# A change to a kernel

A Trainium2 kernel in raw Bass. Each change is traced through the code before it is run; then its result is given, and at the end why.

## The inputs

The reference program's inputs, by name, type and shape:

~~~text
x: float32 [16, 1024, 128]
adj: int32 [16, 1024, 1024]
L0_gnn_kernel_1: float32 [128, 256]
L0_gnn_bias_1: float32 [256]
L0_gnn_gamma_1: float32 [256]
L0_gnn_beta_1: float32 [256]
L0_gnn_kernel_2: float32 [256, 128]
L0_gnn_bias_2: float32 [128]
L0_gnn_gamma_2: float32 [128]
L0_gnn_beta_2: float32 [128]
L1_gnn_W: float32 [128, 128]
L1_gnn_a: float32 [256]
L2_gnn_a_0: float32 [128, 1]
L2_gnn_a_1: float32 [128, 1]
L2_gnn_a_2: float32 [128, 1]
L2_gnn_a_3: float32 [128, 1]
L3_gnn_W: float32 [128, 128]
L3_gnn_a: float32 [256, 1]
~~~

## The kernel

This version passes the check below. Parts that the changes do not touch are left out, as marked.

~~~python
import numpy as np
import concourse.bass as bass
from concourse import mybir
from contextlib import ExitStack
def gnn_stack_kernel(nc, x_in, adj, k1, b1, g1, be1, k2, b2, g2, be2,
                     w_l1, a_l1, a2_0, a2_1, a2_2, a2_3, w_l3, a_l3, out):
    fp32, i32 = mybir.dt.float32, mybir.dt.int32
    fp16, bf16, u8 = mybir.dt.float16, mybir.dt.bfloat16, mybir.dt.uint8
    ALU = mybir.AluOpType
    ACT = mybir.ActivationFunctionType
    AXX = mybir.AxisListType.X
    P = 128
    B, N, D = x_in.shape
    T = N // P
    C0 = k1.shape[1]
    O2 = C0 // P
    HALF = 512
    CH = N // HALF
    NT = B * T
    LN_EPS, BN_EPS, SLOPE = 1e-5, 1e-3, 0.2
# ... lines 21 to 28 left out
    with ctx:
# ... lines 30 to 74 left out
        with nc.allow_non_contiguous_dma("small weight vectors"), nc.Block() as block:
            @block.sync
            def _(sp):
                for dst, src in loads0:
                    sp.dma_start(dst, src).then_inc(weights_in, 16)
# ... lines 80 to 105 left out
        RSCALE = 1024.0
# ... lines 107 to 111 left out
        with ExitStack() as a_ctx:
# ... lines 113 to 132 left out
            with nc.Block() as block:
# ... lines 134 to 152 left out
                def _(dve):
                    def head(b, par, c):
# ... lines 155 to 163 left out
                        if c == 3:
                            dve.wait_ge(a_rstd, b + 1)
                            for t in range(T):
                                nc.vector.tensor_scalar(xa[:, t, :], xa[:, t, :], mv_a[:, t, 0:1], rs_a[:, t:t + 1],
                                                        ALU.subtract, ALU.mult)
# ... lines 169 to 175 left out
                        if c == T - 1:
                            nc.vector.tensor_tensor(x0[:, par, :, P:2 * P], xa[:, :, :], x0[:, par, :, 0:P],
                                                    ALU.subtract).then_inc(a_h, 1)
# ... lines 179 to 269 left out
        with ExitStack() as m_ctx:
# ... lines 271 to 277 left out
            with nc.Block() as block:
# ... lines 279 to 303 left out
                def _(dve):
                    nc.vector.tensor_scalar(eg[:, :], g_acc[:, :], 1.0 / (B * N), None, ALU.mult).then_inc(m_eg, 1)
# ... lines 306 to 308 left out
                    nc.vector.tensor_tensor(cov[:, :], eg[:, 0:P], ps[:, 1, 0:P], ALU.subtract).then_inc(m_cov, 1)
# ... lines 310 to 321 left out
                    nc.vector.tensor_tensor(shift1[:, :], b1_sb[:, :], mean1[:, :], ALU.subtract)
# ... lines 323 to 336 left out
        with ExitStack() as b_ctx:
            def sbb(name, shape, dt=fp32):
                return sb(name, shape, dt, b_ctx)
            whT_b = sbb("whT_b", [P, 2, N])
            mask_b = sbb("mask_b", [P, 2, T, N], bf16)
# ... lines 342 to 344 left out
            pT_b = sbb("pT_b", [P, 2, N])
# ... lines 346 to 354 left out
            with nc.Block() as block:
# ... lines 356 to 378 left out
                def _(dve):
                    def graph(b, par, fresh):
# ... lines 381 to 396 left out
                        nc.vector.tensor_tensor(row_lo[:, par, :, :], row[:, :, :], row_hi[:, par, :, :], ALU.subtract).then_inc(b_lo, 1)
# ... lines 398 to 412 left out
                def _(act):
# ... lines 414 to 426 left out
                    def people(b, par, k, fresh):
# ... lines 428 to 431 left out
                        nc.scalar.activation(pT_b[:, par, :], psP[par], ACT.Identity, bias=b2_sb[:, 0:1],
                                             scale=1.0 / RSCALE).then_inc(b_pT, 1)
# ... lines 434 to 491 left out
        with nc.allow_non_contiguous_dma("small weight vectors"), nc.Block() as block:
            @block.sync
            def _(sp):
                for dst, src in loads1:
                    sp.dma_start(dst, src).then_inc(weights_in, 16)
# ... lines 497 to 521 left out
        STEEP = 2.0 ** 64
        TINY = 1e-37
        PW = P + 1
        XW = 2 * PW
        MR = 4
        with ExitStack() as c_ctx:
            def sbc(name, shape, dt=fp32):
                return sb(name, shape, dt, c_ctx)
            def csem(name):
                return stage_sem(name)
            cases = ("A", "C")
            mask_A = sbc("mask_A", [P, 2, T, N], bf16)
            mask_C = sbc("mask_C", [P, 2, T, N], bf16)
# ... lines 535 to 542 stand in the diff
            hN, hT = sbc("hN", [P, T, P]), sbc("hT_c", [P, N])
            s_row = {x: sbc(f"s_row_{x}", [P, N]) for x in cases}
            fac = {x: sbc(f"fac_{x}", [P, 2, T, XW], fp16) for x in cases}
            prod = sbc("prod", [P, 2, T, PW])
            hV = sbc("hV", [P, T, PW])
            hTB, ahB = sbc("hTB", [P, N]), sbc("ahB", [P, N])
            g_hi, g_lo, ag_hi, ag_lo = (sbc(n, [P, N], fp16) for n in ("g_hi", "g_lo", "ag_hi", "ag_lo"))
            up_part = sbc("up_part", [P, 2, XW])
            agg = sbc("agg", [P, T, XW])
# ... lines 552 to 557 stand in the diff
            te, us = sbc("te", [P, T]), sbc("us", [P, T])
            arg = sbc("arg", [P, 4, T])
            steep_t = {x: sbc(f"steep_t_{x}", [P, T]) for x in cases}
            ex = {x: sbc(f"ex_{x}", [P, 4, T]) for x in cases}
            rec = sbc("rec", [P, T])
            recB = sbc("recB", [P, T])
            v2 = sbc("v2", [P, 2, 2])
            pen_id = sbc("pen_id", [P, P], bf16)
            a_row, a_top = sbc("a_row", [1, P]), sbc("a_top", [1, 1])
            wsq, wsum = sbc("wsq", [P, P]), sbc("wsum", [P, 2])
            shiftB, a2_use, w_fine = sbc("shiftB", [P, 1]), sbc("a2_use", [P, 1]), sbc("w_fine", [P, 1])
            w_use = sbc("w_use", [P, 2, P])
            mv_2, sc_2, sh_2, vr_2, rs_2 = sbc("mv_2", [P, 2]), sbc("sc_2", [P, 1]), sbc("sh_2", [P, 1]), sbc("vr_2", [P, 1]), sbc("rs_2", [P, 1])
# ... lines 571 to 577 stand in the diff
            for n in ("q_in", "x_in", "q", "qT_made", "x1"):
# ... lines 579 to 588 stand in the diff
                return ps[:, bank:bank + 2, :]
            P_SLOTS = [half(4).rearrange("p a b -> p (a b)"), half(6).rearrange("p a b -> p (a b)")]
            Q_SLOTS = [half(0), half(2)]
            Q_FLAT = Q_SLOTS[0].rearrange("p a b -> p (a b)")
            with nc.Block() as block:
# ... lines 594 to 605 left out
                def _(dve):
# ... lines 607 to 618 left out
                    nc.vector.tensor_scalar(pen_id[:, :], ident[:, :], PEN, None, ALU.mult)
                    nc.vector.memset(log_x[:, :], LOG_X)
                    nc.vector.memset(hV[:, :, :], 1.0)
# ... lines 622 to 646 left out
                    nc.vector.tensor_tensor(sh_2[:, :], be2_sb[:, :], sh_2[:, :], ALU.subtract)
            with nc.Block() as block:
                @block.sync
                def _(sp):
                    def load_mask(x, ring_x, slots, used, b, j):
                        if not (isinstance(b, int) and b == 0 and j < slots):
                            sp.wait_ge(used, b * T + j - slots + 1)
                        sp.dma_start(ring_x[:, j % slots, :], maskT_dram[bass.ds(b, 1), :, j, :].rearrange("a p n -> (a p) n")) \
                            .then_inc(S[x, "ring"][j % slots], 16)
                    def load_q(b):
                        if not (isinstance(b, int) and b == 0):
                            sp.wait_ge(S["A", "qT_made"], b)
                        sp.dma_start(qT[:, :], pTf_dram[bass.ds(b, 1)].rearrange("a p n -> (a p) n")).then_inc(S["A", "q_in"], 16)
                    def run(i, hasC, hasB, hasA, next_q):
                        if hasA:
                            if not isinstance(i, int) or i > 0:
# ... lines 663 to 682 stand in the diff
                            load_q(i + 1)
                        if hasA:
                            for j in range(MR, T):
                                load_mask("A", ring["A"], MR, S["A", "mask"], i, j)
                        if hasB:
                            for j in range(MR, T):
                                load_mask("C", ring["C"], MR, S["C", "mask"], i - 1, j)
# ... lines 690 to 699 left out
                def _(pool):
                    def rstd(x, b):
                        pool.wait_ge(S[x, "var"], b + 1)
                        pool.tensor_tensor(rs_c[x][:, :], rs_c[x][:, :], mhalf[:, :], ALU.pow).then_inc(S[x, "rstd"], 1)
                    def run(i, hasC, hasB, hasA):
                        if hasB:
                            rstd("B", i - 1)
                        if hasA:
                            rstd("A", i)
                        if hasB:
                            rstd("C", i - 1)
# ... lines 711 to 716 left out
                def _(dve):
                    def norm(x, b, src):
                        dve.drain()
                        for t in range(T):
                            nc.vector.bn_stats(st_c[x][:, t, :], src[:, t, :])
                        dve.drain()
                        for t in range(T):
# ... lines 724 to 738 stand in the diff
                    def exponents(x, b, slot):
                        dve.wait_ge(S[x, "cols_made"], b + 1)
                        nc.vector.tensor_copy(cols[:, :, :].rearrange("p t k -> p (t k)"), P_SLOTS[slot][:, 0:2 * T]).then_inc(S[x, "cols"], 1)
                        dve.drain()
                        nc.vector.tensor_scalar(steep_t[x][:, :], cols[:, :, 0], STEEP, None, ALU.mult)
                        nc.vector.tensor_scalar(te[:, :], cols[:, :, 0], top[:, 0:1], None, ALU.subtract)
                        nc.vector.tensor_scalar(us[:, :], cols[:, :, 1], top[:, 0:1], 1.0 - SLOPE, ALU.add, ALU.mult)
                        dve.drain()
                        nc.vector.tensor_scalar(arg[:, 0, :], te[:, :], LOG_X, None, ALU.add)
                        nc.vector.tensor_scalar(arg[:, 1, :], te[:, :], SLOPE, LOG_X, ALU.mult, ALU.add)
                        nc.vector.tensor_scalar(arg[:, 2, :], us[:, :], 0.0, None, ALU.min)
                        nc.vector.tensor_scalar(arg[:, 3, :], us[:, :], -1.0, 0.0, ALU.mult, ALU.min).then_inc(S[x, "args"], 1)
                    def factors(x, b, slot):
                        dve.wait_ge(S[x, "exp"], b + 1)
                        dve.wait_ge(S[x, "wh_made"], b + 1)
                        wh = slot.rearrange("p (t d) -> p t d", t=T)
                        for k in range(2):
                            e = ex[x][:, k, :].unsqueeze(2)
                            nc.vector.tensor_copy(prod[:, k, :, P:PW], e)
                            last = nc.vector.tensor_tensor(prod[:, k, :, 0:P], wh, e.to_broadcast([P, T, P]), ALU.mult)
                            last.then_inc(S[x, "prod"], 1)
                    def low(x, b, k):
                        dve.wait_ge(S[x, "hi"], 2 * b + k + 1)
                        nc.vector.tensor_tensor(fac[x][:, k, :, PW:XW], prod[:, k, :, :], fac[x][:, k, :, 0:PW],
                                                ALU.subtract).then_inc(S[x, "fac"], 1)
                    def make_pos(x, b, j):
                        dve.wait_ge(S[x, "ring"][j % MR], (b * (T // MR) + j // MR + 1) * 16)
                        dve.wait_ge(S[x, "ind"], b * T + j + 1)
                        nc.vector.tensor_tensor(masks[x][:, 0, j, :], masks[x][:, 0, j, :], ring[x][:, j % MR, :],
                                                ALU.min).then_inc(S[x, "pos"], 1)
                    def make_neg(x, b, j):
                        dve.wait_ge(S[x, "pos"], b * T + j + 1)
                        nc.vector.tensor_tensor(masks[x][:, 1, j, :], ring[x][:, j % MR, :], masks[x][:, 0, j, :],
                                                ALU.subtract).then_inc(S[x, "mask"], 1)
                    def gather(x, b, c, q):
                        dve.wait_ge(S[x, "up"], b * T + c + 1)
                        nc.vector.scalar_tensor_tensor(agg[:, c, :], Q_SLOTS[q][:, 1, 0:XW], ex[x][:, 3, c:c + 1], up_part[:, c % 2, :],
                                                       ALU.mult, ALU.add).then_inc(S[x, "agg"], 1)
                    def quotients():
                        dve.drain()
                        nc.vector.tensor_tensor(quo[:, :, :], agg[:, :, 0:PW], agg[:, :, PW:XW], ALU.add)
                        dve.drain()
                        nc.vector.tensor_scalar(rec[:, :].unsqueeze(2), quo[:, :, P:PW], TINY, None, ALU.max)
                        dve.drain()
# ... lines 783 to 792 stand in the diff
                                                       ALU.mult).then_inc(S["B", "wts"], 1)
                    def run(i, hasC, hasB, hasA):
                        if hasA:
                            dve.drain()
                            dve.wait_ge(S["A", "q_in"], i * 16 + 16)
                            nc.vector.tensor_scalar(qT[:, :], qT[:, :], sc_2[:, 0:1], sh_2[:, 0:1], ALU.mult, ALU.add).then_inc(S["A", "q"], 1)
                        if hasB:
                            norm("B", i - 1, xB)
# ... lines 801 to 807 stand in the diff
                            dve.wait_ge(S["A", "x_in"], i * 16 + 16)
                            dve.wait_ge(S["A", "qT_made"], i + 1)
                            nc.vector.tensor_tensor(xA[:, :, :], xA[:, :, :], P_SLOTS[1].rearrange("p (t d) -> p t d", t=T),
                                                    ALU.add).then_inc(S["A", "x1"], 1)
                            norm("A", i, xA)
# ... lines 813 to 824 stand in the diff
                            dve.wait_ge(S["B", "hi"], i)
                            nc.vector.tensor_tensor(g_lo[:, :], hTB[:, :], g_hi[:, :], ALU.subtract)
                            dve.wait_ge(S["B", "ahi"], i)
# ... lines 828 to 846 stand in the diff
                            dve.drain()
# ... lines 848 to 859 stand in the diff
                            dve.wait_ge(S["C", "neg_exp"], i - 1)
                            nc.vector.scalar_tensor_tensor(xC[:, :, :], agg[:, :, P:2 * P], -1.0, xC[:, :, :], ALU.add,
# ... lines 862 to 879 stand in the diff
                        if hasB:
                            weights(i - 1, 6)
                        if hasA:
                            make_pos("A", i, 2)
# ... lines 884 to 886 left out
                        if hasB and (not isinstance(i, int) or i > 1):
                            dve.wait_ge(S["C", "out"], (i - 1) * 16)
                        for c in range(T):
                            if hasA and c + 2 < T:
                                if c + 3 < T:
                                    make_pos("A", i, c + 3)
                                make_neg("A", i, c + 2)
                            if hasB:
                                dve.wait_ge(S["B", "tile"], (i - 1) * T + c + 1)
# ... lines 896 to 899 left out
                                last = nc.vector.scalar_tensor_tensor(xC[:, c, :], Q_SLOTS[c % 2][:, 0, 0:P], recB[:, c:c + 1], xB[:, c, :],
# ... lines 901 to 903 left out
                            nc.vector.tensor_tensor(rec_top[:, 1, :], rec_top[:, 1, :], recB[:, :], ALU.max)
                        if hasB:
                            norm("C", i - 1, xC)
# ... lines 907 to 925 stand in the diff
                                if c + 1 < T:
                                    make_pos("C", i - 1, c + 1)
                                make_neg("C", i - 1, c)
                        if hasA:
                            quotients()
                            nc.vector.tensor_tensor(rec_top[:, 0, :], rec_top[:, 0, :], rec[:, :], ALU.max)
                            for c in range(T):
                                last = nc.vector.scalar_tensor_tensor(xB[:, c, :], quo[:, c, 0:P], rec[:, c:c + 1], xA[:, c, :],
# ... lines 934 to 942 left out
                def _(act):
                    def up(x, b, c, q, before):
                        act.wait_ge(S[x, "tile"], b * T + c + 1)
                        if c >= 2:
                            act.wait_ge(S[x, "agg"], b * T + c - 1)
# ... lines 948 to 953 stand in the diff
                    def keep_s(x, b, slot):
                        act.wait_ge(S[x, "s_made"], b + 1)
                        if not (isinstance(b, int) and b == 0):
                            act.wait_ge(S[x, "ind"], b * T)
                        nc.scalar.copy(s_row[x][:, :], P_SLOTS[slot]).then_inc(S[x, "s_row"], 1)
                    def indicate(x, b, j):
                        if j == 0 and not (isinstance(b, int) and b == 0):
                            act.wait_ge(S[x, "tile"], b * T)
                        if j == 0:
                            act.wait_ge(S[x, "s_row"], b + 1)
                            if x == "C":
                                act.wait_ge(S["B", "tile"], (b + 1) * T)
                        nc.scalar.activation(masks[x][:, 0, j, :], s_row[x][:, :], ACT.Relu, bias=steep_t[x][:, j:j + 1],
                                             scale=STEEP).then_inc(S[x, "ind"], 1)
                    def exps(x, b):
                        act.wait_ge(S[x, "args"], b + 1)
                        nc.scalar.activation(ex[x][:, :, :], arg[:, :, :], ACT.Exp).then_inc(S[x, "exp"], 1)
                    def high(x, b, k):
                        act.wait_ge(S[x, "prod"], 2 * b + k + 1)
                        nc.scalar.copy(fac[x][:, k, :, 0:PW], prod[:, k, :, :]).then_inc(S[x, "hi"], 1)
                    def score_exps(b, j):
                        act.wait_ge(S["B", "gram"], b * T + j + 1)
                        if j >= 2 or not (isinstance(b, int) and b == 0):
                            act.wait_ge(S["B", "wts"], b * T + j - 1)
                        nc.scalar.activation(lk[:, j % 2, :], P_SLOTS[j % 2], ACT.Exp, scale=1.0 - SLOPE)
                        nc.scalar.activation(wts[:, j, :], P_SLOTS[j % 2], ACT.Exp, bias=shiftB[:, 0:1],
                                             scale=SLOPE).then_inc(S["B", "exps"], 1)
                    def run(i, hasC, hasB, hasA):
# ... lines 982 to 987 stand in the diff
                                act.wait_ge(S["B", "hT"], i)
                                nc.scalar.copy(g_hi[:, :], hTB[:, :]).then_inc(S["B", "hi"], 1)
                                nc.scalar.mul(ahB[:, :], hTB[:, :], a2_use[:, 0:1]).then_inc(S["B", "ah"], 1)
                                act.wait_ge(S["B", "ah"], i)
                                nc.scalar.copy(ag_hi[:, :], ahB[:, :]).then_inc(S["B", "ahi"], 1)
                            if c == 4 and hasA:
                                relu_hT("A", i, 1)
                            if c == 5 and hasA:
                                keep_s("A", i, 0)
                        if hasA:
                            exps("A", i)
# ... lines 999 to 1002 left out
                        if hasC:
# ... lines 1004 to 1007 left out
                        if hasA:
                            high("A", i, 0)
                        if hasB:
                            score_exps(i - 1, 3)
                        if hasA:
                            high("A", i, 1)
                        if hasB:
                            score_exps(i - 1, 4)
                        if hasA:
                            indicate("A", i, 0)
                        if hasB:
                            score_exps(i - 1, 5)
                        if hasA:
                            indicate("A", i, 1)
                        if hasB:
                            score_exps(i - 1, 6)
                        if hasA:
                            indicate("A", i, 2)
                        if hasB:
                            score_exps(i - 1, 7)
                        if hasA:
                            for j in range(3, T):
                                indicate("A", i, j)
# ... lines 1031 to 1045 stand in the diff
                    run(0, False, False, True)
                    run(1, False, True, True)
                    with act.Fori(2, B) as i:
                        run(i, True, True, True)
# ... lines 1050 to 1052 left out
                def _(pe):
# ... lines 1054 to 1069 left out
                    def turn_h(x, b, src, slot, used):
                        take(free_p, slot, S[x, used], b + 1)
                        pe.wait_ge(S[x, "h"], b + 1)
                        for t in range(T):
                            last = nc.tensor.transpose(P_SLOTS[slot][:, t * P:t * P + P], src[:, t, 0:P], ident[:, :])
                        last.then_inc(S[x, "hT_made"], 1)
                    def project(x, b):
                        l = 0 if x == "A" else 1
                        take(free_p, 0, S[x, "s_row"], b + 1)
                        pe.wait_ge(S[x, "hT"], b + 1)
                        for c in range(CH):
                            last = nc.tensor.matmul(P_SLOTS[0][:, c * HALF:(c + 1) * HALF], v_rep[:, 2 * l, :],
                                                    hT[:, c * HALF:(c + 1) * HALF], start=True, stop=True)
                        last.then_inc(S[x, "s_made"], 1)
                        take(free_p, 1, S[x, "top"], b + 1)
                        for c in range(CH):
                            last = nc.tensor.matmul(P_SLOTS[1][:, c * HALF:(c + 1) * HALF], v_rep[:, 2 * l + 1, :],
                                                    hT[:, c * HALF:(c + 1) * HALF], start=True, stop=True)
                        last.then_inc(S[x, "t_made"], 1)
                    def columns(x, b):
                        l = 0 if x == "A" else 1
                        take(free_p, 0, S[x, "cols"], b + 1)
                        for t in range(T):
                            last = nc.tensor.matmul(P_SLOTS[0][:, 2 * t:2 * t + 2], hT[:, t * P:t * P + P], v2[:, l, :],
                                                    start=True, stop=True)
                        last.then_inc(S[x, "cols_made"], 1)
                    def values(x, b):
# ... lines 1097 to 1100 left out
                        slot = Q_FLAT if x == "A" else P_SLOTS[1]
                        for t in range(T):
                            last = nc.tensor.matmul(slot[:, t * P:t * P + P], hT[:, t * P:t * P + P], w_use[:, cases.index(x), :],
                                                    start=True, stop=True)
                        last.then_inc(S[x, "wh_made"], 1)
                    def gram(b, j):
                        take(free_p, j % 2, S["B", "exps"], b * T + j + 1)
                        if j == 0:
                            pe.wait_ge(S["B", "lo"], b + 1)
                        pe.wait_ge(S["B", "off"], b * T + j + 1)
                        for c in range(CH):
                            cs = slice(c * HALF, (c + 1) * HALF)
                            js = slice(j * P, j * P + P)
# ... lines 1114 to 1120 stand in the diff
                        for j in range(T):
                            if c == 0:
                                pe.wait_ge(S["B", "wts"], b * T + j + 1)
                            last = nc.tensor.matmul(Q_SLOTS[q][:, 0, 0:PW], wts[:, j, c * P:c * P + P], hV[:, j, :],
                                                    start=(j == 0), stop=(j == T - 1))
                        last.then_inc(S["B", "tile"], 1)
                    def run(i, hasC, hasB, hasA):
# ... lines 1128 to 1134 stand in the diff
                                    last = nc.tensor.transpose(P_SLOTS[1][:, t * P:t * P + P], qT[:, t * P:t * P + P], ident[:, :])
                                last.then_inc(S["A", "qT_made"], 1)
                            if c == 2 and hasB:
                                turn_h("B", i - 1, hV, 0, "hT")
                            if c == 4 and hasA:
                                turn_h("A", i, hN, 1, "hT")
                            if c == 5 and hasA:
                                project("A", i)
                            if c == 6 and hasA:
                                columns("A", i)
                        if hasB:
                            gram(i - 1, 0)
                        if hasA:
                            values("A", i)
                        if hasB:
                            for j in range(1, T):
                                gram(i - 1, j)
                            for c in range(T):
                                weigh(i - 1, c, c % 2)
# ... lines 1154 to 1166 stand in the diff
                        free_p[1] = (S["C", "prod"], 2 * i)
                        free_q[0] = (S["A", "agg"], (i + 1) * T - 1)
                        free_q[1] = (S["A", "agg"], (i + 1) * T)
                    run(0, False, False, True)
# ... lines 1171 to 1185 left out
        with nc.Block() as block:
            @block.vector
            def _(dve):
                nc.vector.tensor_tensor(apart[:, :], sq_all[:, :], deg_all[:, :], ALU.subtract)
# ... lines 1190 to 1217 left out
        adj_i = asb("adj_i", [P, N], i32)
        val, msk, sco, pro, tmp = (asb(n, [P, N]) for n in ("val", "msk", "sco", "pro", "tmp"))
# ... lines 1220 to 1228 left out
        w_all = asb("w_all", [P, T, N])
        RK = asb("RK", [P, T, P])
        pT = asb("pT", [P, N])
        hT, Vn, Tb = asb("hT", [P, N]), asb("Vn", [P, T, P]), asb("Tb", [P, N])
# ... lines 1233 to 1235 left out
        ah = asb("ah", [P, 4, P])
# ... lines 1237 to 1242 left out
        def any_norm_dve(dve, count):
# ... lines 1244 to 1251 left out
            for t in range(T):
                nc.vector.tensor_scalar(cen[:, t, :], xg[:, t, :], lmv[:, t, 0:1], lrs[:, t:t + 1], ALU.subtract, ALU.mult)
            dve.drain()
            nc.vector.tensor_scalar(hg[:, :, :], cen[:, :, :], 0.0, None, ALU.max).then_inc(h_ready, 1)
        with nc.allow_non_contiguous_dma("column blocks of adj"), nc.Block() as block:
# ... lines 1257 to 1283 left out
            def _(dve):
                with dve.If(dve.value_load(redo[0:1, 0:1]) != 0):
                    with dve.Fori(0, B) as b:
                        dve.wait_ge(x_loaded, b * 16 + 16)
                        any_norm_dve(dve, b + 1)
                        with dve.Fori(0, T) as t:
# ... lines 1290 to 1297 left out
                            nc.vector.tensor_scalar(sco[:, :], msk[:, :], 1.0, NEG_SOFT, ALU.subtract, ALU.mult)
# ... lines 1299 to 1317 left out
            def _(act):
                with act.If(act.value_load(redo[0:1, 0:1]) != 0):
                    with act.Fori(0, B) as b:
                        with act.Fori(0, T) as t:
                            n = b * T + t
                            act.wait_ge(logits_ready, n + 1)
                            nc.scalar.activation(pro[:, :], sco[:, :], ACT.Exp, bias=nmax[:, 0:1],
# ... lines 1325 to 1356 left out
        with nc.Block() as block:
# ... lines 1358 to 1379 left out
            def _(dve):
                with dve.If(dve.value_load(redo[0:1, 0:1]) != 0):
# ... lines 1382 to 1387 left out
                    with dve.Fori(0, B) as b:
                        with dve.Fori(0, T) as t:
# ... lines 1390 to 1392 left out
                            for o in range(O2):
                                nc.vector.tensor_scalar(yn[:, o, :], yT[:, o, :], mv1[:, o, 0:1], sc1[:, o:o + 1],
                                                        ALU.subtract, ALU.mult)
# ... lines 1396 to 1436 left out
        (var2, rstd2, g_loaded, q_ready, qT_made, var3, rstd3, hn_ready, hT_made, hT_ready, proj_made, V_ready,
         row_loaded, row_real, score_made, score_ready, score_used, lg_ready, ex_ready, at_ready, atT_made, atT_ready,
         o_made, neg_ready, elu_exp, tile_done, x_saved, ah_ready) = (asem(n) for n in (
            "var2", "rstd2", "g_loaded", "q_ready", "qT_made", "var3", "rstd3", "hn_ready", "hT_made", "hT_ready", "proj_made",
# ... lines 1441 to 1443 left out
        with nc.Block() as block:
# ... lines 1445 to 1471 left out
            def norm_dve(dve, count):
# ... lines 1473 to 1480 left out
                for t in range(T):
                    nc.vector.tensor_scalar(cen[:, t, :], xg[:, t, :], lmv[:, t, 0:1], lrs[:, t:t + 1],
                                            ALU.subtract, ALU.mult)
# ... lines 1484 to 1486 left out
            def _(dve):
                with dve.If(dve.value_load(redo[0:1, 0:1]) != 0):
# ... lines 1489 to 1493 left out
                    with dve.Fori(0, B) as b:
                        dve.drain()
                        dve.wait_ge(g_loaded, b * 32 + 32)
                        nc.vector.tensor_scalar(pT[:, :], pT[:, :], mv2[:, 0, 0:1], sc2[:, 0:1], ALU.subtract, ALU.mult)
# ... lines 1498 to 1565 left out
            def _(act):
                with act.If(act.value_load(redo[0:1, 0:1]) != 0):
                    with act.Fori(0, B) as b:
                        for layer in range(LAYERS):
                            m = b * LAYERS + layer
                            act.wait_ge(hT_made, m + 1)
                            nc.scalar.copy(hT[:, :], pair(0)).then_inc(hT_ready, 1)
# ... lines 1573 to 1602 left out
            def _(pe):
                with pe.If(pe.value_load(redo[0:1, 0:1]) != 0):
                    with pe.Fori(0, B) as b:
# ... lines 1606 to 1609 left out
                        for layer in range(LAYERS):
# ... lines 1611 to 1614 left out
                            last.then_inc(hT_made, 1)
# ... lines 1616 to 1662 left out
~~~

## The check

Each version is built for the chip and then run in the instruction-level simulator with its race detector on. The run must end, and the outputs must be finite and agree with the reference within bounds. A version can fail by a data race, a semaphore race, a deadlock, NaN or inf, wrong values, a read of memory that it has not written, or a refusal by the build. The simulator fills memory that was never written with NaN and refuses most reads of bytes that still belong to an earlier tile. The race detector takes semaphore waits and drains, with what follows from them, as order. Queue order serves between TensorE's matmuls and transposes, except in the row-tile case below; on another engine it does not order a compute instruction's write after an earlier compute instruction's read, whatever the distance. It also counts as data races, when nothing orders them, two engines on one PSUM bank and 32-partition quadrant, reads included; two matmuls from different row tiles of one tiling mode into one bank and quadrant; and two Pool instructions in which different Q7 cores both read or both write the same 16 partitions, the cores being counted from each operand's start partition. A wait on an engine's compute instruction covers its earlier compute instructions. Most reads of SBUF or PSUM bytes last written under another tensor's name are refused, padding included.

## Change 1, to the kernel above

~~~diff
--- before.py
+++ after.py
@@ -535,8 +535,7 @@
             wts = mask_C[:, :, :, :].rearrange("p s t n -> p (s t n)").bitcast(fp32).rearrange("p (t n) -> p t n", t=T)
             masks = {"A": mask_A, "C": mask_C}
             ring = {x: sbc(f"ring_{x}", [P, MR, N], bf16) for x in cases}
-            ring_n = sbc("ring_n", [P, 2, N], bf16)
-            off = sbc("off", [P, 2, N], bf16)
+            off = sbc("off", [P, 4, N], bf16)
             lk = sbc("lk", [P, 2, N])
             xA, xB, xC = sbc("xA", [P, T, P]), sbc("xB", [P, T, P]), sbc("xC", [P, T, P])
             qT = sbc("qT", [P, N])
@@ -552,6 +551,7 @@
             quo = sbc("quo", [P, T, PW])
             st_c = {x: sbc(f"st_{x}", [P, T, 6]) for x in "ABC"}
             mv_c = {x: sbc(f"mv_{x}", [P, T, 2]) for x in "ABC"}
+            sf_c = {x: sbc(f"sf_{x}", [P, T]) for x in "ABC"}
             rs_c = {x: sbc(f"rs_{x}", [P, T]) for x in "ABC"}
             top = sbc("top", [P, 1])
             cols = sbc("cols", [P, T, 2])
@@ -571,7 +571,7 @@
             log_x = sbc("log_x", [P, 1])
             S = {}
             for x in cases:
-                for n in ("var", "rstd", "h", "hT_made", "hT", "s_made", "s_row", "t_made", "top", "cols_made", "cols",
+                for n in ("var", "rstd", "shift", "h", "hT_made", "hT", "s_made", "s_row", "t_made", "top", "cols_made", "cols",
                           "args", "exp", "ind", "wh_made", "prod", "hi", "fac", "pos", "mask", "tile", "up", "agg", "done"):
                     S[x, n] = csem(f"{x}_{n}")
                 S[x, "ring"] = [csem(f"{x}_ring{k}") for k in range(MR)]
@@ -579,10 +579,10 @@
                 S["A", n] = csem(f"A_{n}")
             for n in ("neg", "neg_exp", "out"):
                 S["C", n] = csem(f"C_{n}")
-            for n in ("var", "rstd", "h", "hT_made", "hT", "hi", "ah", "ahi", "lo", "off", "gram", "exps", "wts", "tile",
+            for n in ("var", "rstd", "shift", "h", "hT_made", "hT", "hi", "ah", "ahi", "lo", "off", "gram", "exps", "wts", "tile",
                       "done"):
                 S["B", n] = csem(f"B_{n}")
-            S["B", "ring"] = [csem(f"B_ring{k}") for k in range(2)]
+            S["B", "ring"] = [csem(f"B_ring{k}") for k in range(4)]
             (c_var, c_rstd, c_arow_made, c_atop, c_atop_made, c_norms, c_wok) = (csem(n) for n in (
                 "c_var", "c_rstd", "c_arow_made", "c_atop", "c_atop_made", "c_norms", "c_wok"))
             def half(bank):
@@ -663,20 +663,20 @@
                                 sp.wait_ge(S["A", "done"], i)
                             sp.dma_start(xA[:, :, :], x_v[bass.ds(i, 1)].rearrange("a p t d -> (a p) t d")).then_inc(S["A", "x_in"], 16)
                         if hasB:
-                            for j in range(2):
-                                load_mask("B", ring_n, 2, S["B", "off"], i - 1, j)
+                            for j in range(4):
+                                load_mask("B", off, 4, S["B", "gram"], i - 1, j)
                         if hasA:
                             for j in range(MR):
                                 load_mask("A", ring["A"], MR, S["A", "mask"], i, j)
                         if hasB:
-                            for j in range(2, 5):
-                                load_mask("B", ring_n, 2, S["B", "off"], i - 1, j)
+                            for j in range(4, 6):
+                                load_mask("B", off, 4, S["B", "gram"], i - 1, j)
                         if hasC:
                             sp.wait_ge(S["C", "done"], i - 1)
                             sp.dma_start(out_v[bass.ds(i - 2, 1)].rearrange("a p t d -> (a p) t d"), xC[:, :, :]).then_inc(S["C", "out"], 16)
                         if hasB:
-                            for j in range(5, T):
-                                load_mask("B", ring_n, 2, S["B", "off"], i - 1, j)
+                            for j in range(6, T):
+                                load_mask("B", off, 4, S["B", "gram"], i - 1, j)
                             for j in range(MR):
                                 load_mask("C", ring["C"], MR, S["C", "mask"], i - 1, j)
                         if next_q:
@@ -724,15 +724,10 @@
                             nc.vector.bn_aggr(mv_c[x][:, t, :], st_c[x][:, t, :])
                         dve.drain()
                         nc.vector.tensor_scalar(rs_c[x][:, :], mv_c[x][:, :, 1], LN_EPS, None, ALU.add).then_inc(S[x, "var"], 1)
-                    def normed(x, b, src, dst, relu):
+                    def shift(x, b):
                         dve.wait_ge(S[x, "rstd"], b + 1)
-                        for t in range(T):
-                            last = nc.vector.tensor_scalar(dst[:, t, 0:P], src[:, t, :], mv_c[x][:, t, 0:1], rs_c[x][:, t:t + 1],
-                                                           ALU.subtract, ALU.mult)
-                        if relu:
-                            dve.drain()
-                            last = nc.vector.tensor_scalar(dst[:, :, 0:P], dst[:, :, 0:P], 0.0, None, ALU.max)
-                        last.then_inc(S[x, "h"], 1)
+                        nc.vector.scalar_tensor_tensor(sf_c[x][:, :], mv_c[x][:, :, 0], -1.0, rs_c[x][:, :], ALU.mult,
+                                                       ALU.mult).then_inc(S[x, "shift"], 1)
                     def highest(x, b, slot):
                         dve.wait_ge(S[x, "t_made"], b + 1)
                         nc.vector.reduce_max(top[:, :], P_SLOTS[slot], AXX).then_inc(S[x, "top"], 1)
@@ -783,10 +778,8 @@
                         nc.vector.reciprocal(rec[:, :], rec[:, :])
                         dve.drain()
                     def off_tile(b, j):
-                        dve.wait_ge(S["B", "ring"][j % 2], (b * (T // 2) + j // 2 + 1) * 16)
-                        if not (isinstance(b, int) and b == 0 and j < 2):
-                            dve.wait_ge(S["B", "gram"], b * T + j - 1)
-                        nc.vector.tensor_scalar(off[:, j % 2, :], ring_n[:, j % 2, :], 1.0, 0.0, ALU.subtract, ALU.min).then_inc(S["B", "off"], 1)
+                        dve.wait_ge(S["B", "ring"][j % 4], (b * (T // 4) + j // 4 + 1) * 16)
+                        nc.vector.tensor_scalar(off[:, j % 4, :], off[:, j % 4, :], 1.0, 0.0, ALU.subtract, ALU.min).then_inc(S["B", "off"], 1)
                     def weights(b, j):
                         dve.wait_ge(S["B", "exps"], b * T + j + 1)
                         nc.vector.scalar_tensor_tensor(wts[:, j, :], lk[:, j % 2, :], 1.0, wts[:, j, :], ALU.max,
@@ -801,7 +794,7 @@
                         if hasC:
                             gather("C", i - 2, 0, 0)
                         if hasB:
-                            normed("B", i - 1, xB, hV, True)
+                            shift("B", i - 1)
                         if hasC:
                             gather("C", i - 2, 1, 1)
                         if hasA:
@@ -813,12 +806,12 @@
                         if hasC:
                             gather("C", i - 2, 2, 0)
                         if hasB:
-                            off_tile(i - 1, 0)
-                            off_tile(i - 1, 1)
+                            for j in range(4):
+                                off_tile(i - 1, j)
                         if hasC:
                             gather("C", i - 2, 3, 1)
                         if hasA:
-                            normed("A", i, xA, hN, False)
+                            shift("A", i)
                         if hasC:
                             gather("C", i - 2, 4, 0)
                         if hasB:
@@ -828,19 +821,19 @@
                             nc.vector.tensor_tensor(ag_lo[:, :], ahB[:, :], ag_hi[:, :], ALU.subtract).then_inc(S["B", "lo"], 1)
                         if hasC:
                             gather("C", i - 2, 5, 1)
-                            gather("C", i - 2, 6, 0)
                         if hasA:
                             highest("A", i, 1)
                         if hasC:
+                            gather("C", i - 2, 6, 0)
+                        if hasA:
+                            exponents("A", i, 0)
+                        if hasC:
                             gather("C", i - 2, 7, 1)
-                        if hasA:
-                            exponents("A", i, 0)
                         if hasC:
                             quotients()
                             nc.vector.tensor_tensor(rec_top[:, 2, :], rec_top[:, 2, :], rec[:, :], ALU.max)
                         if hasB:
                             weights(i - 1, 0)
-                            off_tile(i - 1, 2)
                         if hasC:
                             for c in range(T):
                                 nc.vector.tensor_scalar(quo[:, c, 0:P], quo[:, c, 0:P], rec[:, c:c + 1], None, ALU.mult)
@@ -848,12 +841,12 @@
                             nc.vector.tensor_scalar(agg[:, :, 0:P], quo[:, :, 0:P], 0.0, None, ALU.min).then_inc(S["C", "neg"], 1)
                         if hasB:
                             weights(i - 1, 1)
-                            off_tile(i - 1, 3)
+                            off_tile(i - 1, 4)
                         if hasA:
                             factors("A", i, Q_FLAT)
                         if hasB:
                             weights(i - 1, 2)
-                            off_tile(i - 1, 4)
+                            off_tile(i - 1, 5)
                         if hasC:
                             nc.vector.scalar_tensor_tensor(xC[:, :, :], quo[:, :, 0:P], 0.0, xC[:, :, :], ALU.max, ALU.add)
                             dve.drain()
@@ -862,18 +855,17 @@
                                                            ALU.add).then_inc(S["C", "done"], 1)
                         if hasB:
                             weights(i - 1, 3)
-                            off_tile(i - 1, 5)
+                            off_tile(i - 1, 6)
                         if hasA:
                             low("A", i, 0)
                             low("A", i, 1)
                         if hasB:
                             weights(i - 1, 4)
-                            off_tile(i - 1, 6)
+                            off_tile(i - 1, 7)
                         if hasA:
                             make_pos("A", i, 0)
                         if hasB:
                             weights(i - 1, 5)
-                            off_tile(i - 1, 7)
                         if hasA:
                             make_pos("A", i, 1)
                             make_neg("A", i, 0)
@@ -907,19 +899,21 @@
                         if hasA:
                             gather("A", i, 0, 0)
                         if hasB:
-                            normed("C", i - 1, xC, hN, False)
+                            shift("C", i - 1)
                         for c in range(1, T):
                             if hasA:
                                 gather("A", i, c, c % 2)
-                            if c == 4 and hasB:
+                            if c == 2 and hasB:
                                 highest("C", i - 1, 1)
+                            if c == 3 and hasB:
+                                exponents("C", i - 1, 0)
                             if c == 5 and hasB:
-                                exponents("C", i - 1, 0)
-                        if hasB:
-                            factors("C", i - 1, P_SLOTS[1])
-                            make_pos("C", i - 1, 0)
+                                factors("C", i - 1, P_SLOTS[1])
+                            if c == 6 and hasB:
+                                make_pos("C", i - 1, 0)
+                                low("C", i - 1, 0)
+                        if hasB:
                             make_pos("C", i - 1, 1)
-                            low("C", i - 1, 0)
                             low("C", i - 1, 1)
                             make_neg("C", i - 1, 0)
                             for c in range(1, T):
@@ -948,6 +942,12 @@
                         elif before:
                             act.wait_ge(S[before[0], "agg"], (before[1] + 1) * T + c - 1)
                         nc.scalar.mul(up_part[:, c % 2, :], Q_SLOTS[q][:, 0, 0:XW], ex[x][:, 2, c:c + 1]).then_inc(S[x, "up"], 1)
+                    def normed(x, b, src, dst, func):
+                        act.wait_ge(S[x, "shift"], b + 1)
+                        for t in range(T):
+                            last = nc.scalar.activation(dst[:, t, 0:P], src[:, t, :], func, bias=sf_c[x][:, t:t + 1],
+                                                        scale=rs_c[x][:, t:t + 1])
+                        last.then_inc(S[x, "h"], 1)
                     def relu_hT(x, b, slot):
                         act.wait_ge(S[x, "hT_made"], b + 1)
                         nc.scalar.activation(hT[:, :], P_SLOTS[slot], ACT.Relu).then_inc(S[x, "hT"], 1)
@@ -982,6 +982,10 @@
                         for c in range(T):
                             if hasC:
                                 up("C", i - 2, c, c % 2, ("A", i - 1) if hasB and hasA or not isinstance(i, int) or i == B else ("C", i - 3))
+                            if c == 0 and hasB:
+                                normed("B", i - 1, xB, hV, ACT.Relu)
+                            if c == 3 and hasA:
+                                normed("A", i, xA, hN, ACT.Identity)
                             if c == 2 and hasB:
                                 act.wait_ge(S["B", "hT_made"], i)
                                 nc.scalar.copy(hTB[:, :], P_SLOTS[0]).then_inc(S["B", "hT"], 1)
@@ -1031,15 +1035,20 @@
                         for c in range(T):
                             if hasA:
                                 up("A", i, c, c % 2, ("C", i - 2) if hasC else ("A", i - 1) if hasB else None)
+                            if c == 0 and hasB:
+                                normed("C", i - 1, xC, hN, ACT.Identity)
+                            if c == 1 and hasB:
+                                relu_hT("C", i - 1, 1)
                             if c == 2 and hasB:
-                                relu_hT("C", i - 1, 1)
-                            if c == 3 and hasB:
                                 keep_s("C", i - 1, 0)
-                        if hasB:
-                            exps("C", i - 1)
-                            indicate("C", i - 1, 0)
-                            indicate("C", i - 1, 1)
-                            high("C", i - 1, 0)
+                            if c == 4 and hasB:
+                                exps("C", i - 1)
+                            if c == 5 and hasB:
+                                indicate("C", i - 1, 0)
+                            if c == 6 and hasB:
+                                high("C", i - 1, 0)
+                                indicate("C", i - 1, 1)
+                        if hasB:
                             high("C", i - 1, 1)
                             for j in range(2, T):
                                 indicate("C", i - 1, j)
@@ -1114,7 +1123,7 @@
                             nc.tensor.matmul(P_SLOTS[j % 2][:, cs], ag_hi[:, js], g_hi[:, cs], start=True, stop=False)
                             nc.tensor.matmul(P_SLOTS[j % 2][:, cs], ag_hi[:, js], g_lo[:, cs], start=False, stop=False)
                             nc.tensor.matmul(P_SLOTS[j % 2][:, cs], ag_lo[:, js], g_hi[:, cs], start=False, stop=False)
-                            last = nc.tensor.matmul(P_SLOTS[j % 2][:, cs], pen_id[:, :], off[:, j % 2, cs], start=False, stop=True)
+                            last = nc.tensor.matmul(P_SLOTS[j % 2][:, cs], pen_id[:, :], off[:, j % 4, cs], start=False, stop=True)
                         last.then_inc(S["B", "gram"], 1)
                     def weigh(b, c, q):
                         take(free_q, q, S["B", "done"], b * T + c + 1)
@@ -1128,7 +1137,7 @@
                         for c in range(T):
                             if hasC:
                                 attend("C", i - 2, c, c % 2)
-                            if c == 0 and hasA:
+                            if c == 1 and hasA:
                                 take(free_p, 1, S["A", "x1"], i + 1)
                                 pe.wait_ge(S["A", "q"], i + 1)
                                 for t in range(T):
@@ -1154,13 +1163,13 @@
                         for c in range(T):
                             if hasA:
                                 attend("A", i, c, c % 2)
+                            if c == 1 and hasB:
+                                turn_h("C", i - 1, hN, 1, "hT")
                             if c == 2 and hasB:
-                                turn_h("C", i - 1, hN, 1, "hT")
+                                project("C", i - 1)
                             if c == 3 and hasB:
-                                project("C", i - 1)
+                                columns("C", i - 1)
                             if c == 4 and hasB:
-                                columns("C", i - 1)
-                            if c == 5 and hasB:
                                 values("C", i - 1)
                     def after(i):
                         free_p[0] = (S["C", "cols"], i)
~~~

### Trace

1. The hunks, in order.
 - Buffers: `ring_n` goes and `off` grows to [P,4,N] bf16. `sf_c` is new, [P,T] per case. There are new `shift` semaphores, and B's ring semaphores go from 2 to 4.
 - SP: B's mask loads land in `off`, 4 slots, released by `gram`, split 0-3, 4-5, 6-7.
 - DVE: `normed` becomes `shift`; `off_tile` works in place; `highest`, `exponents`, `factors`, `make_pos` and `low` move.
 - ACT: `normed` is added, and C's relu, keep, exps, indicate and high move into A's tile loop.
 - PE: `off` is indexed j % 4. The q transpose moves to c == 1, and C's turn, project, columns and values each move one tile earlier.

2. Space. `ring_n` held 2·1024·2 = 4096 B and `off` the same; `off` now holds 8192 B. The growth is three `sf_c` of 32 B, 96 B in all. The persistent tensors are left out, so no total can be formed. Semaphores grow by 3 + 2; the printed lists of this stage come to about 93. The Trainium skill gives 256 per core; the others are hidden.

3. Can a mask DMA overwrite an `off` slot in use? With T = 8, `load_mask` waits `used >= b * T + j - slots + 1`. For b=0, j=4 that is gram ≥ 1, so `gram(0,0)` has finished reading slot 0. For b=1, j=0 it is gram ≥ 5, the finish of tile 4, the slot's previous user. For j=7 it is tile 3 of the same b. `gram` waited on `off`, so the DVE write is covered too. For b=0, j<4 the slots are fresh.

4. Ring counts. Each of the 4 semaphores gets two DMAs per b. `(b * (T // 4) + j // 4 + 1) * 16` gives 16 for (0,0), 32 for (0,4), 48 for (1,0). Are two DMAs ever in flight on one semaphore, which the DMA page of the Trainium skill warns about? The later one waits on `gram`, behind `off`, behind the earlier full count. No.

5. The in-place `tensor_scalar` reads and writes the same elements in the same AP, giving min(m−1, 0), the old value. The order from DMA to DVE to PE is `ring`, then `off`.

6. SP cycle? DVE calls off 0-3 before the gram phase, off 4 after weights 1, off 5 after weights 2, off 6 after weights 3, off 7 after weights 4. Loads 4 and 5 need gram 0 and 1, which need off 0 and 1. The store that follows in SP waits `C done`, which DVE raises after off 5 and before weights 3; loads 4 and 5 stand before that store. Load 6 follows the store and needs gram 2; off 6 comes after `C done`. Load 7 needs gram 3. Weights 4 needs gram 4, hence off 4, already made. No cycle.

7. `shift` computes (mean · −1) · rstd over [P,T] operands, with mean at step 2. `norm` drains after `bn_aggr`, and `rstd` is waited. ACT then computes func(x·rs + sf) with [P,1] operands, which the instruction takes. The result is (x−mean)·rstd, with Relu for B, as before up to rounding. Each `sf` column is written before ACT passes `shift`; Pool's write of `rs` is covered through DVE's `rstd` wait.

8. Does ACT's new write to `hV` race with weigh's reads from the previous graph? DVE waited `S["B","tile"]` through all T tiles of that graph before this `shift("B")`. Ordered. The write to `hN` for A comes after ACT's earlier wait on C's `hT_made`, and for C after A's. Column P of `hV` comes from the memset and is not touched.

9. Can DVE or DMA overwrite what ACT's `normed` reads? `xB` is rewritten after DVE waited `hi` and `ahi`, later ACT instructions. `xA` is reloaded after `A done`, behind waits on A's exps. `xC`, `rs` and `sf` for C change in the next run, after DVE waited `exp` and `ind` of C. All are covered by the rule on earlier instructions.

10. Removed drain: B's `normed` held one. Next come a gather, the `xA` add and `norm("A")`, which starts with a drain; with no A, off tiles and the g_lo work follow, on other buffers with their own waits. `exponents` and `quotients` keep their drains.

11. First half, middle trip. PE: attend 0, attend 1, q transpose, attend 2, turn B. DVE waits `qT_made` after gather 1; gather 1 needs attend 1 and up 1, both ahead of the transpose or independent of it. ACT's `normed("B")` follows up 0 and needs `shift("B")`, after gather 0. `normed("A")` follows up 3 and needs gather 3, then shift A; up 3 stands before it. Turn A at c=4 then runs, and relu follows up 4. Project at c=5 gives `t_made` for `highest`, after gather 5. Columns at c=6 follows attend 6, which needs gather 4 only. Gather 6 stands before `exponents`, and attend 7 needs gather 5. No cycle.

12. Second half. Gather 0, shift C, ACT normed C (after up 0), PE turn C (after attend 1), relu (after up 1), project (after attend 2), keep_s (after up 2), highest (after gather 2), columns (after attend 3), exponents (after gather 3), values (after attend 4; slot 1 freed by `top`). Exps follows up 4 and needs args after gather 3. Factors follows gather 5; high 0 follows up 6 and needs `prod`. Gather 6 needs up 6, issued before high 0. `make_pos` 0 needs ind 0, after up 5; low 0 needs high 0. Up 7 and gather 7 then follow. Every wait looks back.

13. C's early work against live data. `prod` is rewritten after `low` A, with norm C's drains between and `hi` waited. `arg` is rewritten after DVE waited `exp` A. Exps writes `ex["C"]` after `args`, and DVE had passed all C gathers, which waited `up`. Fac C is written by `high` after `indicate("C",…,0)` waited C's tiles; that call also waits B's tiles before touching mask_C, which holds `wts`. Hence `indicate` 0 at c=5 before `high` at c=6 is needed, and it is so.

14. PSUM. P slots pass through `take`: turn C frees by `hT`, project by `s_row` and `top`, columns by `cols`, values by `prod`; `after` names (C cols, i) and (C prod, 2i), matching b = i−1. The q transpose on slot 1 waits that count. `hT` is rewritten by relu only after a later PE transpose, past the old readers.

15. Edges. Run 0 has only A: the transpose at c=1 has no new need. `qT` reload waits `qT_made`. With no A, the DVE loop over c in 1..7 still calls C's parts in order, as do ACT and PE.

16. The riskiest new access is ACT's write of `hV` for B, closed by `dve.wait_ge(S["B", "tile"], (i - 1) * T + c + 1)` ahead of the next `shift`; next is the mask DMA into `off`, closed by its `gram` wait. No fault was found; hidden space and rounding remain as small risks. The forecast is a pass.

Verdict before the run: it passes the check (chance of passing: 88 in 100).

### Result

The version passed the check.

## Why change 1 passed

A near version deadlocked:

~~~text
DeadlockException: Deadlock detected!
simulate(): machine quiescent with 24 timeline(s) still parked — deadlock:
  core 0 I-2866: parked on SemWait { wait: SyncWait { sync_type: semaphore, id: 137, ant_name: Some("C_var"), wait_mode: sem_ge_reg, wait_value: None, wait_reg: Some("Pool_Pool___fori_2854_i_snap_2857") }, receive_overhead_ns: 35 }
  core 0 I-3488: parked on SemWait { wait: SyncWait { sync_type: semaphore, id: 191, ant_name: Some("B_ring1"), wait_mode: sem_ge_reg, wait_value: None, wait_reg: Some("DVE_tmp_3473") }, receive_overhead_ns: 7 }
[cut]
~~~

From that version to this one:

~~~diff
--- before.py
+++ after.py
@@ -670,5 +670,5 @@
                                 load_mask("A", ring["A"], MR, S["A", "mask"], i, j)
                         if hasB:
-                            for j in range(4, 5):
+                            for j in range(4, 6):
                                 load_mask("B", off, 4, S["B", "gram"], i - 1, j)
                         if hasC:
@@ -676,5 +676,5 @@
                             sp.dma_start(out_v[bass.ds(i - 2, 1)].rearrange("a p t d -> (a p) t d"), xC[:, :, :]).then_inc(S["C", "out"], 16)
                         if hasB:
-                            for j in range(5, T):
+                            for j in range(6, T):
                                 load_mask("B", off, 4, S["B", "gram"], i - 1, j)
                             for j in range(MR):
~~~

The easiest place to break is the single SP queue, which carries both B's mask loads and the store of `xC`. Before the store SP runs `sp.wait_ge(S["C", "done"], i - 1)`. DVE raises `done` only after `weights(i - 1, 2)` and `off_tile(i - 1, 5)`, and `off_tile` first waits `S["B", "ring"][j % 4]`. So load 5 must be issued before the store; `for j in range(4, 6)` does that. Loads 4 and 5 wait only for grams 0 and 1, which need earlier off tiles. Load 6 may follow the store, because `off_tile(i - 1, 6)` stands after `done`.

The near version had `range(4, 5)` before the store and `range(5, T)` after it. Load 5 then waited behind the store, the store for `done`, and DVE, ahead of `done`, for load 5. The message fits: I-3488 waits on `B_ring1` through a DVE register, and 5 % 4 is 1. I-2866, on `C_var` through a Pool register, is downstream, since DVE never reached `norm("C", ...)`. SP's own parked line is cut, so that half of the pair is likely. The rule comes from the code: an engine does not pass its own unmet wait.

On a chip. No chip run of this version is shown, and a pass in the simulator leaves that open.

The trace in hindsight. Step 6 decided it: it sets loads 4 and 5 before the store, `C done` after off 5, and off 6 after `C done`, the order that the near version broke. Two statements in the trace are false, and neither changes the forecast. Step 1 says that C's relu, keep, exps, indicate and high move into A's tile loop; relu and `keep_s` were in that loop already and moved one tile earlier, and `high` 1 and `indicate` from 2 on stay after it. Step 13 says that `indicate` 0 must stand before `high`; ACT has already waited for all of the previous C graph's tiles in `up("C", i - 2, c, ...)`, through `act.wait_ge(S[x, "tile"], b * T + c + 1)`, so the write of `fac` does not need that order. Recounted: 93 printed semaphores; gram thresholds 1, 5 and tile 3; ring counts 16, 32, 48. The pass settles for the simulator the doubts on hidden space and rounding in step 16. Steps 9, 12 and 14 rested partly on left-out lines: the increment of `A done`, the waits of `values` and the body of `take`. Step 16 named the write of `hV` as the riskiest access, while the near run shows the SP load order to be the tighter place.

To carry over. When loads are regrouped around a store on one queue, find which load the consumer waits for before it raises the store's semaphore; that load must be issued ahead of the store.
